# A change to a kernel

A Trainium2 kernel in raw Bass. Each change is traced through the code before it is run; then its result is given, and at the end why.

## The inputs

From the reference program:

~~~python
kernel_name = 'mk_metaformer_d2_conv_nchw256_r2_cfa984'
~~~

The reference program's inputs, by name, type and shape:

~~~text
x: float32 [8, 128, 64, 64]
L0_conv_w1: float32 [32, 128]
L0_conv_b1: float32 [32]
L0_conv_wd: float32 [32, 1, 3, 3]
L0_conv_bd: float32 [32]
L0_conv_w2: float32 [72, 32]
L0_conv_b2: float32 [72]
L0_ffn_W_gat: float32 [128, 16]
L0_ffn_att_src: float32 [4, 4]
L0_ffn_att_dst: float32 [4, 4]
L0_ffn_b_gat: float32 [16]
L0_ffn_ln_gamma: float32 [16]
L0_ffn_ln_beta: float32 [16]
L0_ffn_W1: float32 [4, 128, 256]
L0_ffn_b1: float32 [4, 256]
L0_ffn_W2: float32 [4, 256, 128]
L0_ffn_b2: float32 [4, 128]
L0_ffn_edge_index: int32 [2, 524288]
L1_conv_ln_w: float32 [128]
L1_conv_ln_b: float32 [128]
L1_conv_skip_scale: float32 [1]
L1_conv_proj_w: float32 [128, 128]
L1_conv_proj_b: float32 [128]
L1_conv_W_in: float32 [16, 132]
L1_conv_conv_w: float32 [96, 1, 3]
L1_conv_conv_b: float32 [96]
L1_conv_dt_bias: float32 [4]
L1_conv_A_log: float32 [4]
L1_conv_D: float32 [4]
L1_conv_rms_w: float32 [32]
L1_conv_W_out: float32 [32, 16]
L1_ffn_W_gat: float32 [128, 16]
L1_ffn_att_src: float32 [4, 4]
L1_ffn_att_dst: float32 [4, 4]
L1_ffn_b_gat: float32 [16]
L1_ffn_ln_gamma: float32 [16]
L1_ffn_ln_beta: float32 [16]
L1_ffn_W1: float32 [4, 128, 256]
L1_ffn_b1: float32 [4, 256]
L1_ffn_W2: float32 [4, 256, 128]
L1_ffn_b2: float32 [4, 128]
L1_ffn_edge_index: int32 [2, 524288]
~~~

## The kernel

This version passes the check below. Parts that the changes do not touch are left out, as marked.

~~~python
import numpy as np
import concourse.bass as bass
from concourse import mybir
from contextlib import ExitStack
f32=mybir.dt.float32
u32=mybir.dt.uint32
i32=mybir.dt.int32
bf16=mybir.dt.bfloat16
ALU=mybir.AluOpType
ACT=mybir.ActivationFunctionType
AX=mybir.AxisListType
P=128
# ... lines 13 to 23 left out
    def start(self, eng): eng.sem_inc(self.sem, LEAD)
    def of(self, eng, i): eng.wait_ge(self.sem, i+LEAD+1)
    def before(self, eng, i, buffers): eng.wait_ge(self.sem, i+LEAD+1-buffers)
class Room:
# ... lines 28 to 30 left out
    def sb(self,n,s,d=f32):
        return self.ctx.enter_context(self.nc.sbuf_tensor(f"{self.tag}_{n}",s,d))
    def pb(self,n,s,d=f32):
        return self.ctx.enter_context(self.nc.psum_tensor(f"{self.tag}_{n}",s,d))
    def sem(self,n): return self.nc.alloc_semaphore(f"{self.tag}_{n}")
    def flags(self,names): return [Flag(self.sem(n)) for n in names.split()]
# ... lines 37 to 39 left out
class Stores:
    def __init__(self, room, name):
        self.sems=room.pair(name)
        self.done,=room.flags(name+"_done")
    def start(self, eng): self.done.start(eng)
# ... lines 45 to 51 left out
    def of(self, k, par): return self.sems[par][k%2]
# ... lines 53 to 71 left out
class Norm:
    def __init__(self, nc, room, name, mean_w, eps, source, arrived, dest, dest_free):
# ... lines 74 to 79 left out
        self.logged,=room.flags(name+"_logged")
        self.mean=room.pb(name+"_mean",[P,T])
        self.var=room.pb(name+"_var",[P,T])
        self.averaged,self.centred,self.squared,self.spread,self.scaled,self.normed=room.flags(
            " ".join(name+"_"+s for s in ("averaged","centred","squared","spread","scaled","normed")))
    def pe_start(self,pe):
        self.averaged.start(pe)
        self.spread.start(pe)
# ... lines 88 to 90 left out
    def act_start(self,act):
        self.squared.start(act)
        self.scaled.start(act)
# ... lines 94 to 98 left out
    def pe_var(self,pe,i,par):
        self.squared.of(pe,i)
        self.logged.before(pe,i,1)
        self.nc.tensor.matmul(self.var[:,:],self.mean_w,self.sq[:,par,:],start=True,stop=True).then_inc(self.spread.sem,1)
    def dve_centre(self,dve,i,par):
# ... lines 104 to 106 left out
        self.nc.vector.tensor_tensor(self.cen[:,par,:],self.source(i,par),self.mean[:,:],ALU.subtract).then_inc(self.centred.sem,1)
    def act_square(self,act,i,par):
        self.centred.of(act,i)
        self.spread.before(act,i,2)
        self.nc.scalar.activation(self.sq[:,par,:],self.cen[:,par,:],ACT.Square).then_inc(self.squared.sem,1)
    def act_root(self,act,i,par):
        self.spread.of(act,i)
# ... lines 114 to 116 left out
        self.nc.scalar.activation(self.rstd[:,par,:],self.log[:,par,:],ACT.Exp,scale=-0.5).then_inc(self.scaled.sem,1)
    def dve_scale(self,dve,i,par):
        self.scaled.of(dve,i)
        self.dest_free(dve,i,par)
        self.nc.vector.tensor_tensor(self.dest(i,par),self.cen[:,par,:],self.rstd[:,par,:],ALU.mult).then_inc(self.normed.sem,1)
def lagged(eng, n, stages, base=0, last_first=False, order=None):
# ... lines 123 to 125 left out
    def step(k, par):
        for j,stage in order:
            if isinstance(k,int) and not 0<=k-j<n: continue
            i=k-j if isinstance(base,int) and base==0 else base+(k-j)
# ... lines 130 to 136 left out
COLS=E//P
HI=256
# ... lines 139 to 143 left out
BLK=64
# ... lines 145 to 163 left out
    return tile.rearrange("p ("+" ".join(names)+") -> p "+" ".join(names),**sizes)[tuple(index)]
class Keep:
    def __init__(self, room):
        self.blkf=room.sb("blkf",[P,HI])
        self.blki=room.sb("blki",[P,HI],u32)
        self.ends=room.sb("ends",[P,2])
        self.first=room.sb("first",[P,1],u32)
        self.hasf=room.sb("hasf",[P,HI])
        self.last_row=room.sb("last_row",[P,HI],u32)
        self.start_row=room.sb("start_row",[P,HI],u32)
class Ordering:
    NS=COLS//BLK
    MERGES=range(BITS+1,BITS+LOGP+1)
    PRE=sum(4*k for k in range(1,BITS))+2*BITS
    def __init__(self, nc, r, edges, src_dram, dst_dram, keep):
        self.nc,self.edges,self.src_dram,self.dst_dram,self.keep=nc,edges,src_dram,dst_dram,keep
        self.ei=r.sb("ei",[P,2,COLS],i32)
        self.keys=[r.sb(f"keys{k}",[P,COLS]) for k in range(2)]
        self.pid_i=r.sb("pid_i",[P,P],i32)
        self.ident=r.sb("ident",[P,P])
        self.tri=r.sb("tri",[P,P])
        self.iota_i=r.sb("iota_i",[P,HI],i32)
        self.iota=r.sb("iota",[P,HI],bf16)
        self.odd_i=r.sb("odd_i",[P,1],i32)
        self.sign=r.sb("sign",[P,1])
        self.samp=r.sb("samp",[P,self.NS],i32)
        self.slo=r.sb("slo",[P,self.NS])
        self.shi=r.sb("shi",[P,self.NS])
        self.part=r.sb("part",[P,self.NS],i32)
        self.ohi=r.sb("ohi",[P,2,P],bf16)
        self.olo=r.sb("olo",[P,2,HI],bf16)
        self.zf=r.sb("zf",[P,HI])
# ... lines 196 to 203 stand in the diff
        self.hots,self.counted,self.side,self.step=r.sem("hots"),r.sem("counted"),r.sem("side"),r.sem("step")
    @staticmethod
    def half(tile,h): return tile[:,h*HALFC:(h+1)*HALFC]
    @staticmethod
    def merge_ops(k):
        return (4*(k-BITS), 16, 2, 28 if k<BITS+LOGP else 14)
    def ops_before(self,k): return self.PRE+sum(sum(self.merge_ops(m)) for m in range(BITS+1,k))
    def sync(self,sp):
        sp.dma_start(self.ei[:,:,:],self.edges.rearrange("a (p c) -> p a c",p=P)).then_inc(self.ei_in,16)
    def pool(self,pool):
        pool.iota(self.pid_i[:,:],pattern=[[1,P]],base=0,channel_multiplier=-1).then_inc(self.iotas,1)
        pool.iota(self.odd_i[:,:],pattern=[[0,1]],base=0,channel_multiplier=1).then_inc(self.iotas,1)
        pool.iota(self.iota_i[:,:],pattern=[[1,HI]],base=0,channel_multiplier=0).then_inc(self.iotas,1)
    def vector(self,dve):
        nc,V,keys,ei,made,cmpd,half,merge_ops=self.nc,self.nc.vector,self.keys,self.ei,self.made,self.cmpd,self.half,self.merge_ops
        laid,step,keep,counted=self.laid,self.step,self.keep,self.counted
        dve.wait_ge(self.iotas,3)
        V.tensor_scalar(self.ident[:,:],self.pid_i[:,:],0,None,ALU.is_equal)
        V.tensor_scalar(self.tri[:,:],self.pid_i[:,:],0,None,ALU.is_gt)
        V.tensor_copy(self.iota[:,:],self.iota_i[:,:])
        V.memset(self.zf[:,:],0.0)
        V.tensor_single_scalar(self.odd_i[:,:],self.odd_i[:,:],1,ALU.bitwise_and).then_inc(made,1)
        dve.wait_ge(made,1)
        V.tensor_scalar(self.sign[:,:],self.odd_i[:,:],-2.0,1.0,ALU.mult,ALU.add).then_inc(made,1)
        dve.wait_ge(self.ei_in,16)
        V.tensor_scalar(ei[:,1,:],ei[:,1,:],float(HI),None,ALU.add).then_inc(made,1)
        dve.wait_ge(made,3)
        V.tensor_single_scalar(ei[:,1,:],ei[:,1,:],15,ALU.logical_shift_left).then_inc(made,1)
        dve.wait_ge(made,4)
        V.tensor_tensor(ei[:,0,:],ei[:,0,:],ei[:,1,:],ALU.bitwise_or).then_inc(made,1)
        dve.wait_ge(made,5)
# ... lines 235 to 238 left out
        def order(a,b,low,high,falls=False,into=None):
            low_to,high_to=into or (low(b),high(b))
            V.tensor_tensor(low_to,low(a),high(a),ALU.max if falls else ALU.min).then_inc(cmpd,1)
            V.tensor_tensor(high_to,low(a),high(a),ALU.min if falls else ALU.max).then_inc(cmpd,1)
# ... lines 243 to 292 left out
                    at=cur[0]
                    for s,m in enumerate(range(6,-1,-1)):
                        dve.wait_ge(cmpd,n[0] if s else joined)
                        a,b=half(keys[at],h),half(keys[1-at],h)
                        order(a,b,lambda t: part_of(t,{m:0},BITS-1),lambda t: part_of(t,{m:1},BITS-1))
                        at=1-at
                cur[0]=at
        SORTED=self.ops_before(BITS+LOGP+1)
        assert n[0]==SORTED and cur[0]==self.final()
        done=keys[cur[0]]
        other=keys[1-cur[0]]
        dve.wait_ge(cmpd,SORTED)
        k_=[0]
        def do(ins):
            k_[0]+=1
            ins.then_inc(step,1)
            dve.wait_ge(step,k_[0])
        do(V.tensor_single_scalar(other[:,:].bitcast(i32),done[:,:].bitcast(i32),15,ALU.logical_shift_right))
        V.tensor_single_scalar(ei[:,0,:],done[:,:].bitcast(i32),32767,ALU.bitwise_and).then_inc(self.lists,1)
        do(V.tensor_scalar(self.samp[:,:],other[:,:].bitcast(i32).rearrange("p (b w) -> p b w",w=BLK)[:,:,BLK-1],-float(HI),None,ALU.add))
        dve.wait_ge(self.lists,1)
        do(V.tensor_scalar(done[:,:],other[:,:].bitcast(i32),-float(HI),None,ALU.add))
        dve.sem_inc(self.lists,1)
        V.tensor_copy(keep.ends[:,0:1],done[:,0:1])
        V.tensor_copy(keep.ends[:,1:2],done[:,COLS-1:COLS])
        V.tensor_copy(keep.first[:,:],done[:,0:1])
        do(V.tensor_single_scalar(self.part[:,:],self.samp[:,:],8,ALU.logical_shift_right))
        do(V.tensor_copy(self.shi[:,:],self.part[:,:]))
        do(V.tensor_single_scalar(self.part[:,:],self.samp[:,:],HI-1,ALU.bitwise_and))
        do(V.tensor_copy(self.slo[:,:],self.part[:,:]))
        for c in range(self.NS):
            if c>=2: dve.wait_ge(counted,c-1)
# ... lines 325 to 335 stand in the diff
        cur=(sum(range(1,BITS))+BITS)%2
        for k in self.MERGES: cur=(cur+1+k-BITS+1+4+1+7)%2
        return cur
    def tensor(self,pe):
        nc,keys,cmpd,laid,half=self.nc,self.keys,self.cmpd,self.laid,self.half
        pe.wait_ge(self.ready,1)
        cur=(sum(range(1,BITS))+BITS)%2
        units=0
        def turn_half(h,at,after):
            nonlocal units
            pe.wait_ge(cmpd,after)
            for u in range(HALFC//(UNIT*P)):
                if units>=BANKS: pe.wait_ge(laid,units-BANKS+1)
                for b in range(UNIT):
                    c=h*HALFC+(u*UNIT+b)*P
                    last=nc.tensor.transpose(self.turn[:,units%BANKS,b,:],keys[at][:,c:c+P],self.ident[:,:])
                last.then_inc(self.turned,1)
                units+=1
        for k in self.MERGES:
            turned_ops,upper,meet,lower=self.merge_ops(k)
            before=self.ops_before(k)
            if k==BITS+1: turn_half(0,cur,before), turn_half(1,cur,before)
            else: turn_half(0,cur,before-14), turn_half(1,cur,before)
            cur=(cur+1+k-BITS)%2
            turn_half(0,cur,before+turned_ops//2)
            turn_half(1,cur,before+turned_ops)
# ... lines 362 to 370 stand in the diff
        cur=(sum(range(1,BITS))+BITS)%2
        units=0
        def lay(h,at,flip=None):
            nonlocal units
            for u in range(HALFC//(UNIT*P)):
                act.wait_ge(self.turned,units+1)
                got_=turn[:,units%BANKS,:,:].rearrange("p b c -> p (b c)")
                to=keys[at][:,h*HALFC+u*UNIT*P:h*HALFC+(u+1)*UNIT*P]
                if flip is None:
                    last=nc.scalar.copy(to,got_)
                else:
                    for (o,w,period,sg) in flip:
                        if w==period:
                            pick=lambda t: t
                        else:
                            pick=lambda t: t.rearrange("p (g x) -> p g x",x=period)[:,:,o:o+w]
                        last=nc.scalar.activation(pick(to),pick(got_),ACT.Copy,scale=sg)
                last.then_inc(self.laid,1)
                units+=1
        for k in self.MERGES:
            q=1<<(k-BITS-1)
            if k<BITS+LOGP: flip=[(0,q,4*q,1.0),(q,2*q,4*q,-1.0),(3*q,q,4*q,1.0)]
            else: flip=[(0,q,2*q,1.0),(q,q,2*q,-1.0)]
            for h in range(2): lay(h,1-cur,flip)
            cur=(cur+1+k-BITS)%2
            for h in range(2): lay(h,1-cur)
            cur=(cur+1+4+1+7)%2
        act.wait_ge(self.lists,1)
        nc.scalar.dma_start(self.src_dram,self.ei[:,0,:]).then_inc(self.lists_out,16)
        act.wait_ge(self.lists,2)
        nc.scalar.dma_start(self.dst_dram.rearrange("(p b) w -> p (b w)",p=P),self.keys[self.final()][:,:]).then_inc(self.lists_out,16)
    def stored(self,eng): eng.wait_ge(self.lists_out,32)
def sort_edges(nc, edges, src_dram, dst_dram, keep, clear, tag):
    with ExitStack() as ctx:
        ctx.enter_context(nc.cleanup_on_exit())
        r=Room(nc,ctx,tag)
        o=Ordering(nc,r,edges,src_dram,dst_dram,keep)
# ... lines 408 to 430 left out
class Bounds:
    FETCH=4
    TURNS=HI//4
    def __init__(self, nc, r, dst_dram, keep):
        self.nc,self.dst_dram,self.keep=nc,dst_dram,keep
# ... lines 436 to 446 left out
        self.sideP=r.pb("edge",[P,1])
# ... lines 448 to 450 left out
    def pool(self,pool):
        pool.iota(self.pid_i[:,:],pattern=[[1,P]],base=0,channel_multiplier=-1).then_inc(self.iotas,1)
        pool.iota(self.node_i[:,:],pattern=[[1,HI]],base=0,channel_multiplier=HI).then_inc(self.iotas,1)
        for i in range(self.TURNS):
# ... lines 455 to 458 left out
            for k in range(self.FETCH):
                c=i*self.FETCH+k
                pool.indirect_dma_start(self.got[:,par,k,:],None,self.dst_dram,bass.IndirectOffsetOnAxis(ap=self.keep.blki[:,c:c+1],axis=0)).then_inc(self.fetched[par],16)
    def vector_start(self,dve):
        V=self.nc.vector
        dve.wait_ge(self.iotas,2)
        V.tensor_scalar(self.shift[:,:],self.pid_i[:,:],1,None,ALU.is_equal)
# ... lines 466 to 468 left out
    def turn(self,dve,i,par):
        V=self.nc.vector
        dve.wait_ge(self.fetched[par],(i-par)*8*self.FETCH+16*self.FETCH)
        V.tensor_tensor(self.le[:,par,:,:],self.got[:,par,:,:],self.node[:,bass.ds(i*self.FETCH,self.FETCH)].unsqueeze(2).broadcast_to([P,self.FETCH,BLK]),ALU.is_le).then_inc(self.compared,1)
        dve.wait_ge(self.compared,i+1)
        V.tensor_reduce(self.within[:,bass.ds(i*self.FETCH,self.FETCH)],self.le[:,par,:,:],AX.X,ALU.add)
    def vector_end(self,dve):
        V,keep=self.nc.vector,self.keep
        n=[0]
        def do(ins):
            n[0]+=1
            ins.then_inc(self.tail,1)
            dve.wait_ge(self.tail,n[0])
        do(V.memset(self.start[:,:],0.0))
        do(V.scalar_tensor_tensor(self.end[:,:],keep.blkf[:,:],float(BLK),self.within[:,:],ALU.mult,ALU.add))
# ... lines 484 to 486 left out
        do(V.tensor_copy(self.start[:,0:1],self.sideP[:,:]))
        do(V.tensor_tensor(keep.hasf[:,:],self.end[:,:],self.start[:,:],ALU.is_gt))
        do(V.tensor_scalar(keep.last_row[:,:],self.end[:,:],-1.0,0.0,ALU.add,ALU.max))
        do(V.tensor_scalar(self.tmp[:,:],keep.hasf[:,:],-1.0,-1.0,ALU.mult,ALU.subtract))
        do(V.tensor_tensor(self.tmp[:,:],self.tmp[:,:],self.spare[:,:],ALU.mult))
        do(V.tensor_tensor(self.start[:,:],self.start[:,:],keep.hasf[:,:],ALU.mult))
        do(V.tensor_tensor(keep.start_row[:,:],self.tmp[:,:],self.start[:,:],ALU.add))
    def tensor_end(self,pe):
        pe.wait_ge(self.ended,1)
        self.nc.tensor.matmul(self.sideP[:,:],self.shift[:,:],self.end[:,HI-1:HI],start=True,stop=True).then_inc(self.moved,1)
# ... lines 497 to 499 left out
def involution(nc, x, w1, b1, wd, w2, bd, b2, pick, ones, x_out, beside, tag="c"):
    with ExitStack() as ctx:
# ... lines 502 to 520 left out
        yP=r.pb("yP",[96,T])
        kP=r.pb("kP",[GK,T])
        eP=[r.pb(f"eP{k}",[P,T]) for k in range(3)]
# ... lines 524 to 528 left out
        squeezed,padded,kernels,biased,added=r.flags("squeezed padded kernels biased added")
        spreadk=r.sem("spread_k")
        times=r.sem("times")
        summed=r.sem("summed")
# ... lines 533 to 543 left out
        def _(sp):
# ... lines 545 to 551 left out
            def stores(b,ip):
                def store(j,par):
                    i=b*TPI+j
                    sp.wait_ge(summed,i*9+9)
# ... lines 556 to 583 left out
        def _(pe):
# ... lines 585 to 591 left out
            def image(b,ip):
# ... lines 593 to 605 left out
                def spread(i,j,par,ip):
# ... lines 607 to 610 left out
                tiles(pe,b,ip,kernel_of,spread)
# ... lines 612 to 636 left out
        def _(dve):
# ... lines 638 to 652 left out
            def image(b,ip):
# ... lines 654 to 656 left out
                def weigh(i,j,par,ip):
                    out.done.before(dve,i,2)
                    def multiply(k):
                        kh,kw=k//3,k%3
                        dve.wait_ge(spreadk,i*9+k+1)
                        if k>=3: dve.wait_ge(summed,i*9+k-2)
                        nc.vector.tensor_tensor(prod[:,k%3,:].rearrange("p (a b) -> p a b",b=W),eP[k%3][:,:].rearrange("p (a b) -> p a b",b=W),xn[ip][:,bass.ds(j*ROWS+kh,ROWS),kw:kw+W],ALU.mult).then_inc(times,1)
                    def add(k):
                        before=img[ip][:,bass.ds(j*T,T)] if k==0 else acc[:,par,:]
                        dve.wait_ge(times,i*9+k+4)
                        if k: dve.wait_ge(summed,i*9+k)
                        nc.vector.tensor_tensor(acc[:,par,:],before,prod[:,k%3,:],ALU.add).then_inc(summed,1)
# ... lines 669 to 673 left out
                    dve.wait_ge(summed,i*9+9)
                    nc.vector.sem_inc(added.sem,1)
                    bounds.turn(dve,i,par)
# ... lines 677 to 682 left out
def heads(nc, x, wg, att, ones, xn_out, table, tag="h"):
    with ExitStack() as ctx:
# ... lines 685 to 692 left out
        hp=[r.pb(f"hp{k}",[P,4,HW]) for k in range(2)]
# ... lines 694 to 698 left out
        rows,copied=r.flags("rows copied")
# ... lines 700 to 741 left out
        def _(act):
# ... lines 743 to 746 left out
            def body(i,par):
                rows.of(act,i)
                t_stores.done.before(act,i,2)
                nc.scalar.copy(hs[:,par,:,:],hp[par][:,:,:]).then_inc(copied.sem,1)
# ... lines 751 to 764 left out
COLS=E//P
HI=256
HW=24
GHALF=16
C=128
NF=20
FAR=1e30
SEND=32
GROUP=64
class Gather:
# ... lines 775 to 792 left out
                self.store(sp,t,par)
                self.load(sp,t*2+par+2,par)
        for par in range(2): self.store(sp,COLS//(2*GHALF)-1,par)
        for par in range(2): sp.wait_ge(self.stored[par],8*COLS//GHALF)
    def tile_stored(self,eng,i):
        for s in self.stored: eng.wait_ge(s,(i+1)*(8*C//GHALF))
    def fetch(self,pool,i,par,first):
        pool.wait_ge(self.ring_in[par],(i-par)*8+16)
        pool.sem_inc(self.gate,1)
        if not first:
            pool.wait_ge(self.stored[par],(i-par)*8)
            pool.sem_inc(self.gate,1)
        for k in range(GHALF):
            pool.indirect_dma_start(self.got[:,par,k,:],None,self.table,bass.IndirectOffsetOnAxis(ap=self.ring[:,par,k:k+1].bitcast(u32),axis=0)).then_inc(self.gathered.of(k,par),16)
    def pool(self,pool):
        self.fetch(pool,0,0,True)
        self.fetch(pool,1,1,True)
        with pool.Fori(1,COLS//(2*GHALF)) as t:
            for par in range(2): self.fetch(pool,t*2+par,par,False)
def attention(nc, keep, src, dst, ad, table, rows_d, state_d, bgat, gamma, beta, eye, gates, beside=None, tag="g"):
    with ExitStack() as ctx0:
        ctx0.enter_context(nc.cleanup_on_exit())
        r0=Room(nc,ctx0,tag)
        nodes=r0.sb("nodes",[P,HI,HW])
        ident=r0.sb("eye",[P,P])
        tail=r0.sb("tail",[P,HW])
        with ExitStack() as ctx:
            ctx.enter_context(nc.cleanup_on_exit())
            r=Room(nc,ctx,tag+"1")
            order=beside(Room(nc,ctx,tag+"s")) if beside else None
            g=Gather(nc,r,src,table,rows_d)
            rowfirst=r.sb("rowfirst",[P,HW])
# ... lines 825 to 837 stand in the diff
            send_gate=r.sem("send_gate")
            first_in=r.sem("first_in")
            d_in=r.pair("d_in")
            e_in=r.pair("e_in")
# ... lines 842 to 848 stand in the diff
            str_=state_d.rearrange("(p c) f -> p c f",p=P)
            block=ctx.enter_context(nc.Block())
            @block.sync
            def _(sp):
                sp.dma_start(nodes[:,:,:],table.rearrange("(p n) f -> p n f",p=P)).then_inc(n_in,16)
                sp.dma_start(ident[:,:],eye).then_inc(n_in,16)
                if order: order.sync(sp)
                g.sync(sp)
            @block.gpsimd
            def _(pool):
                if order: order.pool(pool)
                pool.wait_ge(n_in,32)
                pool.sem_inc(send_gate,1)
                for i in range(HI//SEND):
                    par=i%2
                    if i>=2:
                        pool.wait_ge(sent[par],(i-par)//2*SEND*16)
                        pool.sem_inc(send_gate,1)
                    for k in range(i*SEND,(i+1)*SEND):
                        pool.indirect_dma_start(ad,bass.IndirectOffsetOnAxis(ap=keep.start_row[:,k:k+1],axis=0),nodes[:,k,20:24],None).then_inc(sent[par],16)
                pool.indirect_dma_start(rowfirst[:,:],None,table,bass.IndirectOffsetOnAxis(ap=keep.first[:,:],axis=0)).then_inc(first_in,16)
                g.pool(pool)
# ... lines 871 to 877 stand in the diff
                        nc.scalar.dma_start(ds[:,0,1:C+1],dstc[:,0:C]).then_inc(d_in[0],16)
                    else:
                        spread.before(act,i,2)
                        nc.scalar.dma_start(ds[:,par,:],dstc[:,bass.ds(i*C-1,C+1)]).then_inc(d_in[par],16)
# ... lines 882 to 890 stand in the diff
                for s in out_in: act.wait_ge(s,N//2*16)
                if order: order.stored(act)
            @block.vector
            def _(dve):
                if order: order.vector(dve)
                V=nc.vector
                for f in (same,broken,known,shaped,leaky,topped,fallen,shifted,spread,summed): f.start(dve)
                def tile(i,par):
                    begin=isinstance(i,int) and i==0
# ... lines 900 to 940 stand in the diff
                V.tensor_copy(tail[:,:],out[:,1,C,:])
            if order: block.tensor(order.tensor)
        with ExitStack() as ctx:
            ctx.enter_context(nc.cleanup_on_exit())
            r=Room(nc,ctx,tag+"2")
            NR=25
            tot=r.sb("tot",[P,HI,HW])
            meta=r.sb("meta",[P,3,HW])
            tops=r.sb("tops",[P,NF])
            joins=r.sb("joins",[NF,4,P])
            row=r.sb("row",[NF,10,P])
            flag=r.sb("flag",[1,P])
            bring=r.sb("bring",[P,NR])
            node_i=r.sb("node_i",[P,3],i32)
            node=r.sb("node",[P,2])
            count_i=r.sb("count_i",[P,HI],i32)
            count=r.sb("count",[P,HI])
            to_row=r.sb("to_row",[P,P])
            to_col=r.sb("to_col",[P,HI])
            moving=r.sb("moving",[P,2,2,HI])
            carried=r.sb("carried",[P,HI,NF])
            ctop=r.sb("ctop",[P,HI,4])
            cflag=r.sb("cflag",[P,HI])
            self4=r.sb("self4",[P,HI,4])
            top=r.sb("top",[P,HI,4])
            hasbrk=r.sb("hasbrk",[P,HI])
            par3=r.sb("par",[P,3,16])
            eps=r.sb("eps",[P,1])
            m1=r.sb("m1",[P,GROUP,4])
            mt=r.sb("mt",[P,GROUP,4])
            x3=r.sb("x3",[P,3,GROUP,4])
            big=r.sb("big",[P,GROUP,16])
# ... lines 973 to 981 left out
            rowsP=r.pb("rowsP",[NF,4,P])
            topsP=r.pb("topsP",[NF,P])
            colP=r.pb("colP",[P,2,32])
            movedP=[r.pb(f"movedP{k}",[P,2,HI]) for k in range(2)]
# ... lines 986 to 1010 left out
            def _(pool):
                pool.iota(count_i[:,:],pattern=[[1,HI]],base=0,channel_multiplier=0).then_inc(counting,1)
                for i in range(HI//GROUP):
# ... lines 1014 to 1016 left out
                    for k in range(i*GROUP,(i+1)*GROUP):
                        pool.indirect_dma_start(tot[:,k,:],None,state_d,bass.IndirectOffsetOnAxis(ap=keep.last_row[:,k:k+1],axis=0)).then_inc(fetched[i],16)
# ... lines 1019 to 1034 left out
            def _(act):
                nc.scalar.preload_act_table_set("natural_log_exp_and_others")
                turn=[0]
                def go(o,i,f,**kw):
                    turn[0]+=1
                    act.wait_ge(a_go,turn[0])
                    nc.scalar.activation(o,i,f,**kw).then_inc(a_done,1)
                go(row[:,5:7,:],row[:,5:7,:],ACT.Exp)
                for q in range(HI//GROUP):
                    go(x3[:,:,:,:],x3[:,:,:,:],ACT.Exp)
                    go(one[:,:],one[:,:],ACT.Ln,bias=eps[:,0:1])
                    go(one[:,:],one[:,:],ACT.Exp,scale=-0.5)
                    go(ex[:,:,:],ex[:,:,:],ACT.Exp)
            @block.vector
            def _(dve):
# ... lines 1050 to 1052 left out
                def do(ins):
                    n[0]+=1
                    ins.then_inc(step,1)
                    dve.wait_ge(step,n[0])
# ... lines 1057 to 1061 left out
                do(V.tensor_copy(meta[:,0,:],keep.ends[:,0:1].broadcast_to([P,HW])))
                do(V.tensor_copy(meta[:,1,:],keep.ends[:,1:2].broadcast_to([P,HW])))
                do(V.tensor_tensor(meta[:,2,:],meta[:,0,:],meta[:,1,:],ALU.is_equal))
                do(V.tensor_copy(tops[:,0:16].rearrange("p (h e) -> p h e",e=4),tail[:,20:24].unsqueeze(2).broadcast_to([P,4,4])))
# ... lines 1066 to 1071 left out
                do(V.tensor_tensor(joins[:,0,1:P],rowsP[:,0,1:P],joins[:,2,0:P-1],ALU.is_equal))
# ... lines 1073 to 1075 left out
                do(V.tensor_scalar(row[:,0,:],joins[:,0,:],-1.0,FAR,ALU.add,ALU.mult))
                do(V.tensor_scalar(row[:,1,:],joins[:,1,:],-1.0,FAR,ALU.add,ALU.mult))
# ... lines 1078 to 1080 left out
                do(V.tensor_tensor_scan(row[:,4,:],row[:,1,:],row[:,2,:],-FAR,ALU.add,ALU.max))
                do(V.memset(row[:,7,0:1],-FAR))
                do(V.tensor_copy(row[:,7,1:P],row[:,4,0:P-1]))
                do(V.tensor_tensor(row[:,7,:],row[:,7,:],row[:,1,:],ALU.add))
                do(V.tensor_tensor(row[:,5,:],row[:,7,:],row[:,4,:],ALU.subtract))
                do(V.tensor_tensor(row[:,6,:],row[:,2,:],row[:,4,:],ALU.subtract))
# ... lines 1087 to 1094 left out
                do(V.tensor_copy(node_i[:,0:1],keep.ends[:,0:1]))
# ... lines 1096 to 1098 left out
                do(V.tensor_scalar(to_row[:,:],count[:,0:P],node[:,0:1],None,ALU.is_equal))
                do(V.tensor_scalar(to_col[:,:],count[:,:],node[:,1:2],None,ALU.is_equal))
# ... lines 1101 to 1105 left out
                def send(k):
                    if k>=2: dve.wait_ge(moved,k-1)
                    for f in range(2*k,min(2*k+2,NR)):
                        ins=V.tensor_scalar(moving[:,k%2,f%2,:],to_col[:,:],bring[:,f:f+1],None,ALU.mult)
                    ins.then_inc(put,1)
                def take(k):
                    dve.wait_ge(moved,k+1)
                    if k<10: ins=V.tensor_copy(carried[:,:,2*k:2*k+2],movedP[k%2][:,:,:].rearrange("p f n -> p n f"))
                    elif k<12: ins=V.tensor_copy(ctop[:,:,2*k-20:2*k-18],movedP[k%2][:,:,:].rearrange("p f n -> p n f"))
                    else: ins=V.tensor_copy(cflag[:,:],movedP[k%2][:,0,:])
                    ins.then_inc(used,1)
# ... lines 1117 to 1122 left out
                bc=lambda a,w: a.unsqueeze(2).broadcast_to([P,HI,w])
                do(V.tensor_scalar(cflag[:,:],cflag[:,:],-1.0,FAR,ALU.add,ALU.mult))
# ... lines 1125 to 1128 left out
                do(V.tensor_scalar(hasbrk[:,:],keep.hasf[:,:],-1.0,FAR,ALU.add,ALU.mult))
# ... lines 1130 to 1132 left out
                b4=lambda a: a.unsqueeze(3).broadcast_to([P,G,4,4])
                bg=lambda a,w: a.unsqueeze(2).broadcast_to([P,G,w])
                par=lambda k: par3[:,k,:].unsqueeze(1).broadcast_to([P,G,16])
                def group(q):
# ... lines 1137 to 1140 left out
                    V.tensor_tensor(x3[:,0,:,:],m1[:,:,:],mt[:,:,:],ALU.subtract)
                    V.tensor_tensor(x3[:,1,:,:],ctop[:,s,:],mt[:,:,:],ALU.subtract)
                    do(V.tensor_tensor(x3[:,2,:,:],self4[:,s,:],mt[:,:,:],ALU.subtract))
# ... lines 1144 to 1159 left out
                    do(V.tensor_tensor(big[:,:,:],big[:,:,:],bg(one[:,:],16),ALU.subtract))
# ... lines 1161 to 1185 left out
                    do(V.tensor_tensor(ex[:,:,:],sc[:,:,:],cmp[:,:].unsqueeze(1).broadcast_to([P,4,G]),ALU.subtract))
# ... lines 1187 to 1190 left out
                    do(V.tensor_tensor(gt[:,:,s],ex[:,:,:],cmp[:,:].unsqueeze(1).broadcast_to([P,4,G]),ALU.mult))
# ... lines 1192 to 1195 left out
def experts(nc, x, xn, gates, w1, b1, w2, b2, x_out, beside=None, tag="f"):
    with ExitStack() as ctx:
# ... lines 1198 to 1209 left out
        hP=[r.pb(f"hP{k}",[P,2,T]) for k in range(2)]
        oP=[r.pb(f"oP{k}",[P,T]) for k in range(2)]
# ... lines 1212 to 1216 left out
        up,active,down,gated,summed=r.flags("up active down gated summed")
# ... lines 1218 to 1226 left out
        def _(sp):
# ... lines 1228 to 1233 left out
            def store(i,par):
                summed.of(sp,i*EX+EX-1)
# ... lines 1236 to 1290 left out
        def _(dve):
            gated.start(dve)
            summed.start(dve)
            if bounds: bounds.vector_start(dve)
            dve.wait_ge(w_in,64)
            def tile(i,par,more):
# ... lines 1297 to 1299 left out
                for e in range(EX):
# ... lines 1301 to 1304 left out
                    if e: summed.of(dve,u-1)
                    nc.vector.tensor_tensor(acc[:,par,:],xt[:,par,:] if e==0 else acc[:,par,:],part[:,e%2,:],ALU.add).then_inc(summed.sem,1)
                if bounds: bounds.turn(dve,i,par)
# ... lines 1308 to 1312 left out
def mamba_in(nc, x, lnw, lnb, wdt, dtb, ones, xs_out, dt_out, tag="m1"):
    with ExitStack() as ctx:
# ... lines 1315 to 1330 left out
        dP=r.pb("dP",[NDT,T])
# ... lines 1332 to 1337 left out
        affine,stepped,lined,sized,decayed,logged,softened=r.flags("affine stepped lined sized decayed logged softened")
# ... lines 1339 to 1368 left out
        def _(act):
# ... lines 1370 to 1375 left out
            def softplus(i,par):
# ... lines 1377 to 1382 left out
                nc.scalar.activation(soft[:,par,:],mag[:,par,:],ACT.Exp,scale=-1.0).then_inc(decayed.sem,1)
# ... lines 1384 to 1387 left out
        def _(dve):
# ... lines 1389 to 1396 left out
            def scale(i,par):
# ... lines 1398 to 1404 left out
            lagged(dve,TILES,[lambda i,p:n1.dve_centre(dve,i,p),lambda i,p:n1.dve_scale(dve,i,p),lambda i,p:n2.dve_centre(dve,i,p),scale,soften],order=[3,1,2,0,4])
# ... lines 1406 to 1421 left out
K=32
# ... lines 1423 to 1427 left out
def mamba_core(nc, xs, dt, wx, wb, wc, wz, cw, cb, alog_row, alog_col, dcol, consts, y_out, tag="m2"):
    with ExitStack() as ctx:
# ... lines 1430 to 1438 left out
        ds=r.sb("ds",[P,1])
        tri=r.sb("tri",[P,K])
        after=r.sb("after",[P,P])
        same=r.sb("same",[P,P])
# ... lines 1443 to 1445 left out
        keep=r.sb("keep",[P,T])
# ... lines 1447 to 1451 left out
        X,Bc,Cc,Z=[r.sb(n,[P,2,T]) for n in ("X","B","C","Z")]
# ... lines 1453 to 1476 left out
        pj=[r.pb(f"pj{k}",[P,T]) for k in range(2)]
        sg=[r.pb(f"sg{k}",[P,T]) for k in range(2)]
        GP=r.pb("G",[P,T])
        SPs=r.pb("S",[P,T])
        YP=r.pb("Y",[P,T])
        YO=r.pb("YO",[P,T])
# ... lines 1483 to 1492 left out
        stored,=r.flags("stored")
        pT,pA,pX,pB,pC,pZ,segs,gs,ss,cds,ys,yos=r.flags("pT pA pX pB pC pZ segs gs ss cds ys yos")
        stepped,hX,hB,hC,hZ,exs,cde,eas,scop,xbs,pbs=r.flags("stepped hX hB hC hZ exs cde eas scop xbs pbs")
        dtt,dat,rs,scn,sX,sB,sC,sZ,xtt,btt,xd,gm,dec,ms,d0,tm,pb0,s1,sts,car,yy1,yy2,yy3=r.flags("dtt dat rs scn sX sB sC sZ xtt btt xd gm dec ms d0 tm pb0 s1 sts car yy1 yy2 yy3")
        block=ctx.enter_context(nc.Block())
        V,A,TE=nc.vector,nc.scalar,nc.tensor
        def images(eng, stages, begin=None):
            with eng.Fori(0,B) as b:
                if begin: begin(b)
                lagged(eng,UNITS,stages,base=b*UNITS,last_first=True)
        @block.sync
        def _(sp):
            small=((cws[:,:,:],cw.partition_broadcast(P)),(wzs[:,:,:],wz),(hb[:,:],cb),(arow[:,:],alog_row.partition_broadcast(P)),(acol[:,:],alog_col),(ds[:,:],dcol))
            for d,s in small: sp.dma_start(d,s).then_inc(w_in,16)
            for d,n in ((tri[:,:],"tri"),(after[:,:],"after"),(same[:,:],"same"),(blk[:,:],"block"),(place[:,:,:],"place"),(expand[:,:,:],"expand"),(keep[:,:],"keep"),(perm[:,:],"perm")):
# ... lines 1508 to 1545 left out
        def _(pe):
            for f in (pT,pA,pX,pB,pC,pZ,segs,gs,ss,cds,ys,yos): f.start(pe)
# ... lines 1548 to 1563 left out
            def middle(i,q):
                dat.of(pe,i)
                yy1.before(pe,i,1)
                TE.matmul(YO[:,0:CH*H],same[:,:],dAT[:,q,:],start=True,stop=True).then_inc(cds.sem,1)
# ... lines 1568 to 1580 left out
                last.then_inc(gs.sem,1)
# ... lines 1582 to 1610 left out
        def _(act):
# ... lines 1612 to 1614 left out
            A.activation(arow[:,:],arow[:,:],ACT.Exp)
            A.activation(acol[:,:],acol[:,:],ACT.Exp).then_inc(aexp,1)
            act.wait_ge(w_ready,1)
            def halves(i,q):
                pA.of(act,i)
                scn.before(act,i,2)
                A.activation(dA[:,q,:],pj[1][:,:],ACT.Copy,scale=acol[:,0:1]).then_inc(stepped.sem,1)
                for k,(p,bank,flag,used) in enumerate(((pX,0,hX,sX),(pB,1,hB,sB),(pC,0,hC,sC),(pZ,1,hZ,sZ))):
# ... lines 1623 to 1625 left out
                    A.activation(half[:,k,:],pj[bank][:,:],ACT.Identity,scale=0.5,**kw)
                    A.activation(tan[:,k,:],pj[bank][:,:],ACT.Tanh,scale=0.5,**kw).then_inc(flag.sem,1)
            def middle(i,q):
# ... lines 1629 to 1631 left out
                A.activation(cd[:,:],YO[:,0:CH*H],ACT.Exp).then_inc(cde.sem,1)
                ms.before(act,i,1)
                dec.before(act,i,1)
                for c in range(4):
                    segs.of(act,i*4+c)
                    A.activation(EX[:,c*16:c*16+16,:],sg[c%2][:,:].rearrange("p (a l) -> p a l",l=K),ACT.Exp).then_inc(exs.sem,1)
                scn.of(act,i)
                yy1.before(act,i,2)
                A.activation(EA[:,q,:],ac[:,q,:],ACT.Exp).then_inc(eas.sem,1)
                xd.of(act,i)
                ys.before(act,i,2)
                for s in range(SP):
                    last=A.activation(XB[:,q,:,s,:],xdt[:,q,:].rearrange("p (a d) -> p a d",d=HD),ACT.Copy,scale=blk[:,s:s+1])
# ... lines 1645 to 1647 left out
                A.copy(S1[:,:,:],SPs[:,:].rearrange("p (c x) -> p x c",x=32)).then_inc(scop.sem,1)
                sts.of(act,i)
                yos.before(act,i,2)
                for s in range(SP):
                    last=A.activation(PB[:,q,1:CH,:,s,:],ST[:,q,:].rearrange("p (h x c) -> p c h x",h=H,c=CH)[:,0:CH-1,:,:],ACT.Copy,scale=blk[:,s:s+1])
# ... lines 1653 to 1655 left out
        def _(dve):
# ... lines 1657 to 1672 left out
            trib=lambda n: tri[:,:].unsqueeze(1).broadcast_to([P,n,K])
            def ahead(i,q):
# ... lines 1675 to 1680 left out
                V.tensor_tensor(dAT[:,q,:].rearrange("p (c h) -> p c h",h=H),d,arow[:,:].unsqueeze(1).broadcast_to([P,CH,H]),ALU.mult).then_inc(dat.sem,1)
                dat.of(dve,i)
                segs.of(dve,i*4-1)
                V.tensor_tensor(R[:,:,:],dAT[:,q,:].unsqueeze(2).broadcast_to([P,CH*H,K]),trib(CH*H),ALU.mult).then_inc(rs.sem,1)
                stepped.of(dve,i)
                eas.before(dve,i,2)
                V.tensor_tensor_scan(ac[:,q,:],keep[:,:],dA[:,q,:],0.0,ALU.mult,ALU.add).then_inc(scn.sem,1)
                for k,(h_,s_,o) in enumerate(((hX,sX,X),(hB,sB,Bc),(hC,sC,Cc),(hZ,sZ,Z))):
                    h_.of(dve,i)
                    if k==0: ys.before(dve,i,2)
                    if k==1: gs.before(dve,i,2)
# ... lines 1692 to 1703 left out
                V.tensor_tensor(xdt[:,q,:].rearrange("p (c h d) -> p c h d",h=H,d=HD),XT[:,:].rearrange("p (c h d) -> p c h d",h=H,d=HD),d.unsqueeze(3).broadcast_to([P,CH,H,HD]),ALU.mult).then_inc(xd.sem,1)
            def middle(i,q):
# ... lines 1706 to 1708 left out
                V.tensor_tensor(xdec[:,:].rearrange("p (a d) -> p a d",d=HD),xdt[:,q,:].rearrange("p (a d) -> p a d",d=HD),EX[:,:,K-1:K].broadcast_to([P,CH*H,HD]),ALU.mult).then_inc(dec.sem,1)
                gs.of(dve,i)
# ... lines 1711 to 1714 left out
                V.tensor_tensor(M[:,q,:,:].rearrange("p (c h) l -> p c h l",h=H),EX[:,:,:].rearrange("p (c h) l -> p c h l",h=H),Gm[:,:].rearrange("p (c l) -> p c l",l=K).unsqueeze(2).broadcast_to([P,CH,H,K]),ALU.mult).then_inc(ms.sem,1)
# ... lines 1716 to 1718 left out
                V.tensor_copy(D0[:,:,1:CH].rearrange("p (h x) c -> p h x c",h=H),cv[:,:,1:CH].unsqueeze(2).broadcast_to([P,H,HD,CH-1])).then_inc(d0.sem,1)
                s1.before(dve,i,1)
                car.before(dve,i,1)
                V.tensor_tensor(tmp[:,:].rearrange("p (h x) -> p h x",h=H),carry[:,q,:].rearrange("p (h x) -> p h x",h=H),cv[:,:,0:1].broadcast_to([P,H,HD]),ALU.mult).then_inc(tm.sem,1)
                yos.before(dve,i,2)
                V.tensor_tensor(PB[:,q,0,:,:,:],carry[:,q,:].rearrange("p (h x) -> p h x",h=H).unsqueeze(2).broadcast_to([P,H,SP,HD]),blk[:,:].unsqueeze(1).unsqueeze(3).broadcast_to([P,H,SP,HD]),ALU.mult).then_inc(pb0.sem,1)
# ... lines 1725 to 1747 left out
            def begin(b):
# ... lines 1749 to 1751 left out
            images(dve,[ahead,middle,finish],begin)
def core_consts():
    p=np.arange(P)
    f=np.float32
    tri=(p[:,None]%K<=np.arange(K)[None]).astype(f)
    same=(p[:,None]//32==p[None]//32).astype(f)
    after=(same*(p[:,None]%32>p[None]%32)).astype(f)
# ... lines 1759 to 1768 left out
    keep=np.ones((P,T),f)
    keep[:,::K]=0
    return dict(tri=tri,after=after,same=same,block=block,place=place,expand=expand,keep=keep,perm=perm)
# ... lines 1772 to 1789 left out
def mamba_out(nc, y, xs, x, wo, rms, skip, lnw, lnb, pw, pb, same_mean, ones, x_out, tag="m3"):
    with ExitStack() as ctx:
# ... lines 1792 to 1808 left out
        pbs=r.sb("pb",[P,1])
# ... lines 1810 to 1812 left out
        rP=r.pb("rP",[P,2,T])
        oP=r.pb("oP",[P,T])
        qP=r.pb("qP",[P,T])
# ... lines 1816 to 1821 left out
        squared,meaned,logged,rooted,scaled,mixed,skipped,affine,projected,added=r.flags("squared meaned logged rooted scaled mixed skipped affine projected added")
# ... lines 1823 to 1825 left out
        def _(sp):
            for d,s in ((wos[:,:,:],wo),(rm[:,:],rms),(sk[:,:],skip.partition_broadcast(P)),(lw[:,:],lnw),(lb[:,:],lnb),(pws[:,:],pw),(pbs[:,:],pb),(sm[:,:],same_mean),(mw[:,:],ones)):
                sp.dma_start(d,s).then_inc(w_in,16)
            with sp.Fori(0,B) as b:
                with sp.Fori(0,TPI//2) as t:
                    for par in range(2):
                        i=b*TPI+t*2+par
                        scaled.before(sp,i,2)
# ... lines 1834 to 1837 left out
        def _(pe):
# ... lines 1839 to 1848 left out
            def mix(i,par):
                scaled.of(pe,i)
# ... lines 1851 to 1860 left out
        def _(act):
# ... lines 1862 to 1869 left out
            def root(i,par):
                meaned.of(act,i)
                rooted.before(act,i,1)
                scaled.before(act,i,2)
# ... lines 1874 to 1877 left out
                nc.scalar.activation(rs[:,par,:,:],rs[:,par,:,:],ACT.Exp,scale=-0.5).then_inc(rooted.sem,1)
            lagged(act,TILES,[square,root,lambda i,p:None,lambda i,p:nm.act_square(act,i,p),lambda i,p:nm.act_root(act,i,p)],last_first=True)
        @block.vector
        def _(dve):
            nm.dve_start(dve)
            for f in (scaled,skipped,affine,added): f.start(dve)
# ... lines 1884 to 1888 left out
            def scale(i,par):
                rooted.of(dve,i)
                mixed.before(dve,i,2)
                nc.vector.tensor_tensor(yn[:,par,:,:],yt[:,par,:,:],rs[:,par,:,:],ALU.mult).then_inc(scaled.sem,1)
# ... lines 1893 to 1906 left out
            lagged(dve,TILES,[scale,add_skip,lambda i,p:nm.dve_centre(dve,i,p),norm,add_x],last_first=True)
# ... lines 1908 to 1938 left out
def build(nc, a, out):
# ... lines 1940 to 1948 left out
    def attend(l,beside=None):
        attention(nc,keep[l],src[l],dst[l],ad[l],table,rows,state,a[f"bgat{l}"],a[f"gamma{l}"],a[f"beta{l}"],a["c_eye"],gates,beside,tag=f"g{l}")
    def feed(l,x,x_out,beside=None):
        experts(nc,x,xn,gates,a[f"w1_{l}"],a[f"b1_{l}"],a[f"w2_{l}"],a[f"b2_{l}"],x_out,beside,tag=f"f{l}")
    def bounds(l): return lambda room: Bounds(nc,room,dst[l],keep[l])
    with ExitStack() as ctx:
        keep=[Keep(Room(nc,ctx,f"k{l}")) for l in range(2)]
        sort_edges(nc,a["edges0"],src[0],dst[0],keep[0],ad,tag="s0")
        involution(nc,a["x"],a["cw1"],a["cb1"],a["cwd"],a["cw2"],a["cbd"],a["cb2"],a["c_pick"],a["c_ones"],x1,bounds(0))
        project(0,x1)
        attend(0,lambda room: Ordering(nc,room,a["edges1"],src[1],dst[1],keep[1]))
# ... lines 1960 to 1963 left out
        mamba_out(nc,y,xs,x2,a["wo"],a["rms"],a["skip"],a["lnw"],a["lnb"],a["pw"],a["pb"],a["c_same_mean"],a["c_ones"],x3)
# ... lines 1965 to 1967 left out
def laid_out(i):
# ... lines 1969 to 2000 left out
    a["pb"]=col(i[p+"proj_b"])
# ... lines 2002 to 2026 left out
~~~

## The check

Each version is built for the chip and then run in the instruction-level simulator with its race detector on. The run must end, and the outputs must be finite and agree with the reference within bounds. A version can fail by a data race, a semaphore race, a deadlock, NaN or inf, wrong values, a read of memory that it has not written, or a refusal by the build. The simulator fills memory that was never written with NaN and refuses most reads of bytes that still belong to an earlier tile. The race detector takes semaphore waits and drains, with what follows from them, as order. Queue order serves between TensorE's matmuls and transposes, except in the row-tile case below; on another engine it does not order a compute instruction's write after an earlier compute instruction's read, whatever the distance. It also counts as data races, when nothing orders them, two engines on one PSUM bank and 32-partition quadrant, reads included; two matmuls from different row tiles of one tiling mode into one bank and quadrant; and two Pool instructions in which different Q7 cores both read or both write the same 16 partitions, the cores being counted from each operand's start partition. A wait on an engine's compute instruction covers its earlier compute instructions. Most reads of SBUF or PSUM bytes last written under another tensor's name are refused, padding included.

## Change 1, to the kernel above

~~~diff
--- before.py
+++ after.py
@@ -196,8 +196,8 @@
         self.cnt=r.sb("cnt",[P,HI])
         self.incl=r.sb("incl",[P,HI])
         self.turn=r.pb("turn",[P,BANKS,UNIT,P])
-        self.cntP=r.pb("cntP",[P,HI])
-        self.sideP=r.pb("sideP",[P,1])
+        self.cntP=self.turn[:,1,0:2,:].rearrange("p a b -> p (a b)")
+        self.sideP=self.turn[:,0,0,0:1]
         self.ei_in,self.iotas,self.made,self.ready=r.sem("ei_in"),r.sem("iotas"),r.sem("made"),r.sem("ready")
         self.cmpd,self.turned,self.laid=r.sem("cmpd"),r.sem("turned"),r.sem("laid")
         self.lists,self.lists_out=r.sem("lists"),r.sem("lists_out")
@@ -325,11 +325,11 @@
             V.tensor_scalar(self.ohi[:,c%2,:],self.iota[:,0:P],self.shi[:,c:c+1],None,ALU.is_equal)
             V.tensor_scalar(self.olo[:,c%2,:],self.iota[:,:],self.slo[:,c:c+1],None,ALU.is_equal).then_inc(self.hots,1)
         dve.wait_ge(counted,self.NS)
-        do(V.tensor_copy(self.cnt[:,:],self.cntP[:,:]))
+        do(V.tensor_copy(self.cnt[:,:],self.cntP))
         do(V.tensor_tensor_scan(self.incl[:,:],self.cnt[:,:],self.zf[:,:],0.0,ALU.add,ALU.add))
         dve.sem_inc(self.side,1)
         dve.wait_ge(self.side,2)
-        do(V.tensor_scalar(keep.blkf[:,:],self.incl[:,:],self.sideP[:,0:1],None,ALU.add))
+        do(V.tensor_scalar(keep.blkf[:,:],self.incl[:,:],self.sideP,None,ALU.add))
         do(V.tensor_scalar(keep.blkf[:,:],keep.blkf[:,:],float(NBLK-1),None,ALU.min))
         do(V.tensor_copy(keep.blki[:,:],keep.blkf[:,:]))
     def final(self):
@@ -362,9 +362,9 @@
             cur=(cur+1+4+1+7)%2
         for c in range(self.NS):
             pe.wait_ge(self.hots,c+1)
-            nc.tensor.matmul(self.cntP[:,:],self.ohi[:,c%2,:],self.olo[:,c%2,:],start=(c==0),stop=(c==self.NS-1)).then_inc(self.counted,1)
+            nc.tensor.matmul(self.cntP,self.ohi[:,c%2,:],self.olo[:,c%2,:],start=(c==0),stop=(c==self.NS-1)).then_inc(self.counted,1)
         pe.wait_ge(self.side,1)
-        nc.tensor.matmul(self.sideP[:,0:1],self.tri[:,:],self.incl[:,HI-1:HI],start=True,stop=True).then_inc(self.side,1)
+        nc.tensor.matmul(self.sideP,self.tri[:,:],self.incl[:,HI-1:HI],start=True,stop=True).then_inc(self.side,1)
     def scalar(self,act):
         nc,keys,turn=self.nc,self.keys,self.turn
         act.wait_ge(self.ready,1)
@@ -825,13 +825,15 @@
             gs=r.sb("gs",[P,2,C,HW])
             ed=r.sb("ed",[P,2,C,4])
             ds=r.sb("ds",[P,2,C+1])
-            cont=r.sb("cont",[P,C])
-            brk=r.sb("brk",[P,C])
-            pr=r.sb("pr",[P,2,C,4])
+            prc=r.sb("prc",[P,2,4])
             z=r.sb("z",[P,C,4])
             u=r.sb("u",[P,C,4])
             d=r.sb("d",[P,C,4])
-            dd=r.sb("dd",[P,C,4])
+            seam=r.pb("seam",[P,2,C])
+            cont,brk=seam[:,0,:],seam[:,1,:]
+            adm=r.pb("adm",[P,C,4])
+            low=r.pb("low",[P,C,4])
+            wP=r.pb("wP",[P,C,4])
             out=r.sb("out",[P,2,C+1,HW])
             n_in=r.sem("n_in")
             sent=r.pair("sent")
@@ -842,7 +844,7 @@
             g_in=r.pair("g_in")
             out_in=r.pair("out_in")
             began=r.sem("began")
-            same,broken,known,shaped,leaky,topped,fallen,shifted,weighed,spread,summed=r.flags("same broken known shaped leaky topped fallen shifted weighed spread summed")
+            same,broken,known,shaped,scaled,leaky,topped,kept,fallen,shifted,weighed,spread,summed=r.flags("same broken known shaped scaled leaky topped kept fallen shifted weighed spread summed")
             N=COLS//C
             dstc=dst.rearrange("(p b) w -> p (b w)",p=P)
             edr=ad[0:E,:].rearrange("(p c) f -> p c f",p=P)
@@ -871,7 +873,7 @@
             @block.scalar
             def _(act):
                 if order: order.scalar(act)
-                weighed.start(act)
+                for f in (scaled,kept,weighed): f.start(act)
                 for s in sent: act.wait_ge(s,HI//2*16)
                 def tile(i,par):
                     if isinstance(i,int) and i==0:
@@ -882,9 +884,15 @@
                     nc.scalar.dma_start(ed[:,par,:,:],edr[:,bass.ds(i*C,C),:]).then_inc(e_in[par],16)
                     g.tile_stored(act,i)
                     nc.scalar.dma_start(gs[:,par,:,:],rows_d[:,bass.ds(i*C,C),:]).then_inc(g_in[par],16)
+                    shaped.of(act,i)
+                    nc.scalar.activation(low[:,:,:],z[:,:,:],ACT.Copy,scale=0.2).then_inc(scaled.sem,1)
+                    topped.of(act,i)
+                    if not (isinstance(i,int) and i==0): nc.scalar.copy(out[:,par,0,20:24],out[:,1-par,C,20:24])
+                    nc.scalar.copy(out[:,par,1:C+1,20:24],adm[:,:,:]).then_inc(kept.sem,1)
                     shifted.of(act,i)
+                    nc.scalar.activation(wP[:,:,:],u[:,:,:],ACT.Exp)
                     nc.scalar.activation(out[:,par,1:C+1,16:20],u[:,:,:],ACT.Exp)
-                    nc.scalar.activation(dd[:,:,:],d[:,:,:],ACT.Exp).then_inc(weighed.sem,1)
+                    nc.scalar.activation(low[:,:,:],d[:,:,:],ACT.Exp).then_inc(weighed.sem,1)
                     summed.of(act,i)
                     nc.scalar.dma_start(str_[:,bass.ds(i*C,C),:],out[:,par,1:C+1,:]).then_inc(out_in[par],16)
                 paired(act,N,tile,peel=True)
@@ -900,41 +908,42 @@
                     early=isinstance(i,int) and i<2
                     if begin: V.memset(ds[:,0,0:1],-1.0).then_inc(began,1), dve.wait_ge(began,1)
                     landed(dve,d_in,i,par)
-                    V.tensor_tensor(cont[:,:],ds[:,par,1:C+1],ds[:,par,0:C],ALU.is_equal).then_inc(same.sem,1)
+                    V.tensor_tensor(cont,ds[:,par,1:C+1],ds[:,par,0:C],ALU.is_equal).then_inc(same.sem,1)
                     same.of(dve,i)
-                    V.tensor_scalar(brk[:,:],cont[:,:],-1.0,FAR,ALU.add,ALU.mult).then_inc(broken.sem,1)
+                    V.tensor_scalar(brk,cont,-1.0,FAR,ALU.add,ALU.mult).then_inc(broken.sem,1)
                     landed(dve,e_in,i,par)
                     if begin:
                         dve.wait_ge(first_in,16)
                         V.tensor_copy(ed[:,0,0,:],rowfirst[:,20:24]).then_inc(began,1)
                         dve.wait_ge(began,2)
                     for h in range(4):
-                        ins=V.tensor_tensor_scan(pr[:,par,:,h],cont[:,:],ed[:,par,:,h],0.0 if begin else pr[:,1-par,C-1,h:h+1],ALU.mult,ALU.add)
+                        ins=V.tensor_tensor_scan(adm[:,:,h],cont,ed[:,par,:,h],0.0 if begin else prc[:,1-par,h:h+1],ALU.mult,ALU.add)
                     ins.then_inc(known.sem,1)
                     known.of(dve,i)
+                    V.tensor_copy(prc[:,par,:],adm[:,C-1,:])
                     landed(dve,g_in,i,par)
-                    V.tensor_tensor(z[:,:,:],gs[:,par,:,16:20],pr[:,par,:,:],ALU.add).then_inc(shaped.sem,1)
-                    shaped.of(dve,i)
-                    V.scalar_tensor_tensor(z[:,:,:],z[:,:,:],0.2,z[:,:,:],ALU.mult,ALU.max).then_inc(leaky.sem,1)
+                    V.tensor_tensor(z[:,:,:],gs[:,par,:,16:20],adm[:,:,:],ALU.add).then_inc(shaped.sem,1)
+                    scaled.of(dve,i)
+                    V.tensor_tensor(z[:,:,:],z[:,:,:],low[:,:,:],ALU.max).then_inc(leaky.sem,1)
                     leaky.of(dve,i)
                     broken.of(dve,i)
                     if not early: dve.wait_ge(out_in[par],(i-par)*8)
                     if begin: V.memset(out[:,0,0,20:24],-FAR)
-                    else: V.tensor_copy(out[:,par,0,20:24],out[:,1-par,C,20:24])
                     for h in range(4):
-                        ins=V.tensor_tensor_scan(out[:,par,1:C+1,20+h],brk[:,:],z[:,:,h],-FAR if begin else out[:,1-par,C,20+h:21+h],ALU.add,ALU.max)
+                        ins=V.tensor_tensor_scan(adm[:,:,h],brk,z[:,:,h],-FAR if begin else out[:,1-par,C,20+h:21+h],ALU.add,ALU.max)
                     ins.then_inc(topped.sem,1)
                     topped.of(dve,i)
-                    V.tensor_tensor(d[:,:,:],out[:,par,0:C,20:24],out[:,par,1:C+1,20:24],ALU.subtract).then_inc(fallen.sem,1)
-                    V.tensor_tensor(u[:,:,:],z[:,:,:],out[:,par,1:C+1,20:24],ALU.subtract)
+                    kept.of(dve,i)
+                    V.tensor_tensor(u[:,:,:],z[:,:,:],adm[:,:,:],ALU.subtract)
+                    V.tensor_tensor(d[:,:,:],out[:,par,0:C,20:24],adm[:,:,:],ALU.subtract).then_inc(fallen.sem,1)
                     fallen.of(dve,i)
-                    V.tensor_tensor(d[:,:,:],d[:,:,:],brk[:,:].unsqueeze(2).broadcast_to([P,C,4]),ALU.add).then_inc(shifted.sem,1)
+                    V.tensor_tensor(d[:,:,:],d[:,:,:],brk.unsqueeze(2).broadcast_to([P,C,4]),ALU.add).then_inc(shifted.sem,1)
                     weighed.of(dve,i)
-                    V.tensor_tensor(out[:,par,1:C+1,0:16].rearrange("p c (h e) -> p c h e",e=4),gs[:,par,:,0:16].rearrange("p c (h e) -> p c h e",e=4),out[:,par,1:C+1,16:20].unsqueeze(3).broadcast_to([P,C,4,4]),ALU.mult).then_inc(spread.sem,1)
+                    V.tensor_tensor(out[:,par,1:C+1,0:16].rearrange("p c (h e) -> p c h e",e=4),gs[:,par,:,0:16].rearrange("p c (h e) -> p c h e",e=4),wP[:,:,:].unsqueeze(3).broadcast_to([P,C,4,4]),ALU.mult).then_inc(spread.sem,1)
                     spread.of(dve,i)
                     for f in range(NF):
                         h=f//4 if f<16 else f-16
-                        ins=V.tensor_tensor_scan(out[:,par,1:C+1,f],dd[:,:,h],out[:,par,1:C+1,f],0.0 if begin else out[:,1-par,C,f:f+1],ALU.mult,ALU.add)
+                        ins=V.tensor_tensor_scan(out[:,par,1:C+1,f],low[:,:,h],out[:,par,1:C+1,f],0.0 if begin else out[:,1-par,C,f:f+1],ALU.mult,ALU.add)
                     ins.then_inc(summed.sem,1)
                     summed.of(dve,i)
                 paired(dve,N,tile,peel=True)
~~~

### Trace

1. The hunks in order.
- Ordering: `cntP` and `sideP` become views of `turn` (slot 1, slot 0); their uses lose the index.
- attention "1": `cont`, `brk`, `pr`, `dd` leave SBUF. New are SBUF `prc` and PSUM `seam` [P,2,C], `adm`, `low`, `wP` [P,C,4].
- New flags `scaled` and `kept`, started on ACT.
- ACT tile: writes `low` twice, copies `adm` into `out`, copies the carry row, writes `wP`.
- DVE tile: operands move to PSUM, the leaky step uses `low`, the carry comes from `prc`, `u` and `d` swap places.

2. PSUM space. With C=128, `adm`, `low` and `wP` hold 512 fp32 each, 2 KiB, one bank each. `seam` is 1 KiB. With `beside` set, `turn` lives in the same block. BANKS and UNIT are left out. If a slot is one bank and BANKS is 4, the old Ordering took six banks and the new total is 4+4=8, which fits and explains the aliasing. The sum cannot be formed from printed lines.

3. Aliasing on `turn`. Do the `cntP` matmuls meet ACT's last reads of `turn`? PE waits `pe.wait_ge(self.hots,c+1)`. DVE raises `hots` after `dve.wait_ge(cmpd,SORTED)`. The last merge's upper ops read keys that `lay` wrote, so they depend on `laid`; those DVE waits stand in left-out lines. `start=(c==0)` clears the written bits of the slot, and earlier transposes leave no open group. The `sideP` matmul follows `pe.wait_ge(self.side,1)`, raised after `do(V.tensor_copy(self.cnt...))` and the scan, so the read of `cntP` is complete. The later read follows `side>=2`. The printed waits close the handshake over `cntP` and `sideP`.

4. Operand legality. The Trainium skill, "PSUM — Partial Sum Buffer", allows a VectorE instruction at most one tensor input from PSUM, pointer scalars not counted, and engine writes of 4-byte dtypes. The count per instruction:
- `cont` write: none in. `brk`: `cont`.
- First scan: `cont` (PSUM), `ed` (SBUF), carry `prc` (SBUF).
- `z` add: `adm`. Max: `low`.
- Second scan: `brk`, with `z` in SBUF.
- `u`, `d`: `adm`. `d+brk`: `brk`. Spread: `wP`. Final scans: `low`.
Each has one, all fp32.

5. Bank sharing between engines. `seam` is touched by DVE alone.
- `low`: ACT writes after `shaped.of(act,i)`, which follows DVE's `summed.of(dve,i-1)`. DVE reads after `scaled.of`. ACT rewrites after `shifted.of`, which covers the max. DVE scans after `weighed.of`.
- `adm`: ACT reads after `topped.of(act,i)`; DVE touches it again only after `kept.of(dve,i)`. The DVE reads between `known` and `shaped` precede `topped`.
- `wP`: written after `shifted(i)`, read after `weighed(i)`; the previous read is covered by `spread.of(dve,i-1)`.
The pairs alternate strictly, provided the four tensors get separate banks; the allocator is not printed.

6. Same-engine reuse of `adm`. The second scan writes over what `V.tensor_copy(prc...)` and the `z` add read. DVE waits `scaled(i)`, which ACT raised after `shaped(i)`. A wait on `shaped` covers the earlier `prc` copy. For trip i+1 the first scan overwrites what `u` and `d` read: `fallen.of` waits on `d`, and `u` now stands before `d`, so it is covered. The swap serves this.

7. `prc` carry. Trip 0 uses 0.0 and writes `prc[:,0,:]` after `known.of`. Trip 1 reads `prc[:,0,h]` and writes `prc[:,1,:]`. Trip 2 rewrites `prc[:,0,:]` after `known(2)`, later than trip 1's read. Each slot is written before it is read, and holds `adm[:,C-1,:]` before the maximum overwrites it.

8. `z`. ACT reads it for `low`; DVE's in-place max follows `scaled.of`. The value is max(z, 0.2z) as before. `cont` and `brk` of trip i+1 are rewritten after `summed.of(dve,i)`, which covers all reads of trip i.

9. `out[...,20:24]`, now written by ACT. Against the store of trip i-2: DVE waits `out_in[par]` to `(i-par)*8`, which is 16 at i=2 and 16 at i=3, before the scans that raise `topped`, and ACT waits on `topped`. Row 0 at trip 0: `V.memset(out[:,0,0,20:24],-FAR)` precedes `topped(0)`, waited before `d`. The scan carry `out[:,1-par,C,20+h]` is read by DVE after `kept.of(dve,i-1)`. ACT's write of trip i+1 into the other parity follows `topped(i+1)`, after DVE's reads of trip i. These close.

10. The new ACT carry copy reads bytes that ACT itself wrote. At trip 1 `nc.scalar.copy(out[:,1,0,20:24],out[:,0,C,20:24])` reads what `nc.scalar.copy(out[:,0,1:C+1,20:24],adm)` wrote in trip 0. ACT never waits on `kept` directly. The chain runs `kept(0)`, DVE's `kept.of`, `shifted(0)`, ACT's `shifted.of(act,0)`. The write is thus complete before the read. In the other direction, trip 2 writes `out[:,0,C,20:24]`, which ACT read in trip 1; that read stands before `kept(1)` and the same chain covers it. Within one trip the two copies write rows 0 and 1..C of parity `par` and read parity `1-par` and `adm`; they do not overlap.

11. The two writes of `low` on ACT in one trip are ordered through `scaled`, the max, and `shifted`. The next trip's write of `u` by DVE against ACT's two Exp reads: `weighed` sits on the last activation and covers both. `d` is covered likewise.

12. Deadlock. In trip i the order is: ACT issues `ds`, `ed`, `gs` loads; DVE raises `shaped`; ACT `scaled`; DVE `topped`; ACT `kept`; DVE `shifted`; ACT `weighed`; DVE `summed`; ACT stores. The new waits come after all three loads are issued, so DVE's `landed` waits are met. `scaled` and `kept` get their LEAD from `f.start(act)` and one increment per trip, so `of(i)` at i+LEAD+1 is reached by exactly the trip's increment. Their `start` precedes the loop on ACT, as for `weighed`. No cycle forms. Two semaphores are added; the total is not printed.

13. Values. `d` is previous maximum minus current maximum, since `out[:,par,0:C,20:24]` holds the carry and `adm` shifted by one row. `low` then holds exp(d+brk), the old `dd`. `wP` holds exp(u), equal to `out[...,16:20]`. The store after `summed.of(act,i)` is covered for ACT's own writes through `weighed`. `tail` reads `out[:,1,C,:]` after the last `summed.of`. The arithmetic is unchanged.

14. Weighing. No printed line gives a fault that is certain. Open points are the bank total with `beside` set (a build refusal), the left-out `laid` waits under the aliased `turn`, and a possible builder check on scans with PSUM operands. The riskiest new access is ACT's read of `adm` between two DVE uses of that bank, closed by `topped.of(act,i)` and `kept.of(dve,i)`. The version is expected to pass.

Verdict before the run: it passes the check (chance of passing: 70 in 100).

### Result

The version passed the check. It also gave the right result on a Trainium2 chip.

## Why change 1 passed

A near version failed with a data race:

~~~text
PsumBankConflict: PSUM bank conflict (core 0): Activation READ(g01_adm) and the earlier DVE READ(g01_adm) both use PSUM bank 5, partitions 0-31, and nothing orders them: the earlier instruction is DVE instruction #3305 and engine Activation is only synchronized with DVE instructions through #3304.
Prior Instruction I-8879 : DVE TensorTensor wait:S[g01_topped]>=3 out=[dt.float32@g01_u_set:[[512, 128], [1, 512]]] in=[dt.float32@g01_z_set:[[512, 128], [1, 512]], dt.float32@g01_adm_set:[[512, 128], [1, 512]]] op=AluOpType.subtract 
[cut]
~~~

From that version to this one:

~~~diff
--- before.py
+++ after.py
@@ -934,6 +934,6 @@
                     ins.then_inc(topped.sem,1)
                     topped.of(dve,i)
+                    kept.of(dve,i)
                     V.tensor_tensor(u[:,:,:],z[:,:,:],adm[:,:,:],ALU.subtract)
-                    kept.of(dve,i)
                     V.tensor_tensor(d[:,:,:],out[:,par,0:C,20:24],adm[:,:,:],ALU.subtract).then_inc(fallen.sem,1)
                     fallen.of(dve,i)
~~~

The tightest place is `adm`, a PSUM tile of 128×4 fp32, one whole bank, which ScalarE and VectorE both read after the maximum scan. The rule, stated in the check and in the Trainium skill, "PSUM — Partial Sum Buffer": two engines on one bank and quadrant collide, reads against reads included.

After `topped` is raised, ACT runs `nc.scalar.copy(out[:,par,1:C+1,20:24],adm[:,:,:]).then_inc(kept.sem,1)`. DVE reads `adm` for `u` and for `d`. Data flow alone needs `kept` only for `d`, which reads `out[:,par,0:C,20:24]`; the bank rule needs it for `u` too. Here `kept.of(dve,i)` stands before both.

The near version had that wait below `V.tensor_tensor(u[:,:,:],z[:,:,:],adm[:,:,:],ALU.subtract)`. The subtract and ACT's copy then hung on `topped` alone. The message shows this: I-8879, a DVE subtract into `g01_u_set` from `g01_z_set` and `g01_adm_set`, waiting on `g01_topped`, against an Activation read of `g01_adm` in bank 5, with ACT synchronized through #3304 and the read at #3305. The copy is ACT's one printed read of `adm`.

Before change 1 no such pair existed: the maximum went to `out` in SBUF, written and read by DVE. By the skill page the collision raises an error on trn2 and can return wrong data; no run of the near version on a chip is shown.

The trace in hindsight. Step 5 decided it: DVE touches `adm` again only after `kept.of(dve,i)`, and step 14 named that line. One sentence of step 6 is wrong: the swap of `u` and `d` is not what orders the next trip's first scan after the read for `u`, since `summed.of(dve,i)` covers that read in either order. Step 2 guessed BANKS as 4 for its 4+4=8 total, and step 3 rested on left-out `laid` waits; step 5 assumed separate banks, and step 12 left the semaphore total open. The pass settles the three open doubts of step 14: the banks fit with `beside` set, the detector finds the aliased `turn` ordered, and the build accepts scans with PSUM operands. It does not reveal BANKS or UNIT.

To carry over. When a change moves a tile into PSUM and two engines read it, list every access to that bank, reads included, and check that each follows a wait that covers the other engine's last access. A wait placed only where data flows leaves read against read open.
